# A change to a kernel

A Trainium2 kernel in raw Bass. Each change is traced through the code before it is run; then its result is given, and at the end why.

## The inputs

From the reference program:

~~~python
kernel_name = 'mk_perceiver_d1_seqx_r2_ca53b5'
~~~

The reference program's inputs, by name, type and shape:

~~~text
x: float32 [8, 64, 512]
ctx_1024: float32 [8, 1601, 512]
mask_BxS2_ik0: int32 [8, 1601]
L0_xattn_q_w: float32 [512, 512]
L0_xattn_q_b: float32 [512]
L0_xattn_k_w: float32 [512, 512]
L0_xattn_k_b: float32 [512]
L0_xattn_v_w: float32 [512, 512]
L0_xattn_v_b: float32 [512]
L0_attn_W_q: float32 [512, 512]
L0_ffn_gate_w: float32 [512, 8]
L0_ffn_gate_b: float32 [8]
L0_ffn_w1: float32 [8, 512, 2048]
L0_ffn_b1: float32 [8, 2048]
L0_ffn_w2: float32 [8, 2048, 512]
L0_ffn_b2: float32 [8, 512]
~~~

## The kernel

This version passes the check below. Parts that the changes do not touch are left out, as marked.

~~~python
from contextlib import ExitStack
import concourse.bass as bass
from concourse import mybir
ALU = mybir.AluOpType
ACT = mybir.ActivationFunctionType
AX = mybir.AxisListType
F32 = mybir.dt.float32
F32R = mybir.dt.float32r
BF16 = mybir.dt.bfloat16
I32 = mybir.dt.int32
U32 = mybir.dt.uint32
P = 128
BANK = 512
B, S, D = 8, 64, 512
LASTB = B - 1
T = B * S
TT = T // P
C = D // P
# ... lines 19 to 24 left out
NKC = 4
LKP = LK + LK % 2
CC = KP // NKC
E, F = 8, 2048
LASTE = E - 1
NP = F // 512
FC = 4
SLOTS = 176
ST = 2
TAIL = SLOTS - P
HALF = P // 2
BLOCKS = -(-T // SLOTS)
CAP = BLOCKS * SLOTS
HI, LO_TAIL, LO_MAIN = slice(0, SLOTS), slice(P + HALF, P + HALF + TAIL), slice(2 * P, 3 * P)
SCALE = float(HD) ** -0.5
EPS = 1e-5
BK = 96
B_HI, B_LO, B_HI2 = slice(0, E), slice(32, 32 + E), slice(64, 64 + E)
LOWEST = -3.0e38
def steps_of(last):
    steps = []
    for h in range(2):
        v = [("v", h, j) for j in range((KT + 1) // 2)]
        k = [] if h and last else [("k", 1 - h, j) for j in range(2 * NKC)]
        pairs = [[("s", 4 * h + 2 * i + rt, j) for rt in range(2)] for i in range(2) for j in range(NKC)]
        s = [sum(pairs[low:high], []) for low, high in SCORE_WINDOWS]
        e = [("e", 4 * h + r, 0) for r in range(4)]
# ... lines 52 to 61 stand in the diff
            a, r = [("a", 0, j) for j in range(EARLY)], [("r", 0, j) for j in range(EARLY)]
            steps += k[:1] + e[3:] + a[:1] + k[1:2] + r[:1] + a[1:2] + k[2:3] + r[1:2] + a[2:] + k[3:4] + r[2:] + k[4:5] + [("l", 0, 0)] + k[5:6]
        else:
            steps += k[:1] + e[3:] + k[1:6]
# ... lines 66 to 72 stand in the diff
STEPS = [steps_of(False), steps_of(True)]
ITEMS = [[s for s in steps if s[0] in "vskanq"] for steps in STEPS]
KV = [[s for s in items if s[0] in "kv"] for items in ITEMS]
NW = len(ITEMS[0])
NKV = len(KV[0])
FIRST_K = 2 * NKC
FIRST_C, REST_C = slice(0, C // 2), slice(C // 2, C)
# ... lines 80 to 86 stand in the diff
COPIED.insert(COPIED.index("turn1_3"), "turn1_3a")
def filled(name):
    return FILLED.index(name) + 1
def copied(name):
    return COPIED.index(name) + 1
TURNED_BY = [2, TPH + 2, 2 * TPH]
FIRST_TURNS = [(2, 3), (TPH + 2, TPH + 3)]
NEXT_TURNS = {1: (4, 5), 3: (6, 7), 5: (8,), 8: (11, 12), 10: (13,)}
PAIR_OF = [2, 2, 2, 0, 1, 2, 0, 1, 2, 1, 2, 0, 1, 2]
def turns(step):
    if step[0] not in "tw":
        return range(0)
    base, stage = 2 * TPH * (step[1] // 2), 0 if step[0] == "t" else 1 + step[1] % 2
    return range(base + (TURNED_BY[stage - 1] if stage else 0), base + TURNED_BY[stage])
def count(b, last, step):
    return NW * b + FIRST_K + ITEMS[last].index(step) + 1
def keys(k):
    return slice(KC * k, KC * (k + 1) if k < NKC - 1 else LKP)
def wide(bank, k):
    return bank[:, 0:keys(k).stop - KC * k]
def spare(step):
    return step[0] == "v"
RING = [[s for s in items if not spare(s)] for items in ITEMS]
def value_parts(vv, j, n):
    return [[vv[:, 2 * j:2 * j + n, :, rt, rt if hi else 1 - rt, :] for rt in range(2)] for hi in (True, False)]
def by_pair(bank, n):
    return [bank[:, 0:n * 2 * P].rearrange("p (n g r d) -> p n g r d", n=n, g=2, r=2)[:, :, :, rt, :] for rt in range(2)]
def ring_banks(last):
    banks, scored, others, late = [], 0, 0, False
    for kind, a, j in STEPS[last]:
        if kind == "s":
# ... lines 118 to 128 stand in the diff
BANKS = [ring_banks(False), ring_banks(True)]
def bank_of(last, step):
    return step[2] % 2 if spare(step) else BANKS[last][RING[last].index(step)]
def before_bank(b, last, step):
    q = RING[last].index(step)
    bank = BANKS[last][q]
    mine = [m for m in range(q) if BANKS[last][m] == bank]
    if mine:
        return count(b, last, RING[last][mine[-1]])
    other = max(m for m in range(len(RING[0])) if BANKS[0][m] == bank)
    return NW * b + FIRST_K + max(ITEMS[0].index(RING[0][other]) + 1 - NW, min(bank - 3, 0))
def before_pair(b, last, pair, weighed):
    earlier = STEPS[last][:STEPS[last].index(weighed)]
    return count(b, last, [m for m in earlier if m in RING[last] and bank_of(last, m) // 2 == pair][-1])
def pt_before(j):
    last = j - PTD if j >= PTD else max(m for m in range(NPT) if m % PTD == j) - NPT
    return last + 1 + PTD
def layer(nc, x, ctxT, mask, qwT, kwT, vwT, wqT, bias3, v_b, gate_w, gate_b, w1, b1, w2, b2, out):
    with ExitStack() as top:
        def sem(name):
            return top.enter_context(nc.semaphore(name))
        def sb(stack, name, shape, dt):
            return stack.enter_context(nc.sbuf_tensor(name, shape, dt))
        x_rows = nc.dram_tensor("x_rows", (E * CAP, D), F32).ap()
# ... lines 153 to 155 left out
        pairs = [top.enter_context(nc.psum_tensor(n, [P, 2, BANK], F32)) for n in ("work01", "work23", "ptp01", "ptp2_pv")]
        work = [pairs[i // 2][:, i % 2] for i in range(4)]
# ... lines 158 to 160 left out
        ring = work + sums
# ... lines 162 to 172 left out
        with ExitStack() as m:
# ... lines 174 to 185 left out
            smx = sb(m, "smx", [P, 8, NKC], F32)
# ... lines 187 to 197 left out
        with ExitStack() as m:
            hT = sb(m, "hT", [P, C, T], F32)
# ... lines 200 to 220 left out
            before = sb(m, "before", [P, P], BF16)
# ... lines 222 to 257 left out
        wq2 = raw[:].rearrange("p a c n -> p (a c n)")[:, 0:C * D].rearrange("p (c n) -> p c n", c=C)
# ... lines 259 to 283 left out
        w_full = sem("work_bank_full")
        kv_hi = sem("keys_values_hi")
        w_free = sem("work_bank_drained")
# ... lines 287 to 299 left out
        m_full, m_out = sem("mid_psum_full"), sem("mid_psum_copied")
# ... lines 301 to 326 left out
        turn_banks = [work[1], work[2], yb[2], work[3]]
        def sum_parts():
            halves = [slice(2 * HD * rt, 2 * HD * (rt + 1)) for rt in range(2)]
            return [(halves[rt], halves[1 - rt], slice(rt * 2 * P, (rt + 1) * 2 * P)) for rt in range(2)]
        def turned_block(j, units):
            jj = j % (2 * TPH)
# ... lines 333 to 340 left out
        last_banks = [yb[2], yb[3], work[0], work[1]]
# ... lines 342 to 353 left out
        def _(sp):
            def load_chunk(b, k, first=False):
                if not first:
                    own(sp, c_lo, NKC * b + k - 1)
# ... lines 358 to 364 left out
            def load_kw(h):
                cols = slice(h * D // 2, (h + 1) * D // 2)
# ... lines 367 to 369 left out
            for cs, kw_sem, c_sem in ((FIRST_C, ld_kw0, ld_c0), (REST_C, ld_kw[0], ld_raw[0])):
                rows = slice(cs.start * P, cs.stop * P)
# ... lines 372 to 390 left out
            for b in range(LASTB):
                for k in range(NKC):
                    load_chunk(b + 1, k)
                first_rows(b)
                own(sp, pt_full, NPT * b + 3 * TPH)
                load_mask(b + 1)
            first_rows(LASTE)
            sp.wait_ge(c_lo, NKC * B)
            sp.dma_start(wq2, wqT.rearrange("(c p) n -> p c n", p=P)).then_inc(ld2[1], 16)
            sp.wait_ge(w_free, count(LASTB, 1, ("v", 1, TPH - 1)))
            sp.dma_start(b1r[:], b1.rearrange("e (k j) -> (e k) j", j=P)).then_inc(ld2[4], 16)
# ... lines 402 to 426 left out
            def expert(ph, e, fresh=False, last=False):
                for p in range(NP):
                    if p < NP - 1:
                        load_w1(ph, e, p + 1, fresh and p == 0)
                    elif not last:
                        load_w1(ph, e + 1, 0)
                    load_w2(ph, e, p, fresh and p < 2)
                    if p == (2 if fresh else 1) and not last:
                        if fresh:
# ... lines 436 to 456 left out
        def _(pool):
# ... lines 458 to 466 left out
            def ctx_lo(b, k):
                own(pool, c_hi, NKC * b + k + 1)
                sl = slice(k * CC, (k + 1) * CC)
                pool.tensor_tensor(cx[1][:, :, sl], raw[:, k % 2], cx[0][:, :, sl].bitcast(F32),
                                   ALU.subtract).then_inc(c_lo, 1)
            def group_rows(b, g):
# ... lines 473 to 475 left out
                for a in range(HPC):
                    rows, cols = slice(HD * a, HD * (a + 1)), slice(S * (a % 2), S * (a % 2 + 1))
                    low = slice(P + S * (a % 2), P + S * (a % 2 + 1))
# ... lines 479 to 482 left out
            pool.wait_ge(c_lo, NKC)
            for b in range(B):
                group_rows(b, 0)
                group_rows(b, 1)
                if b < LASTB:
                    for k in range(NKC):
# ... lines 489 to 497 left out
            pool.wait_ge(c_lo, NKC * B)
# ... lines 499 to 540 left out
        def _(act):
            def copy(dst, src, signal):
                act.activation(dst, src, ACT.Copy).then_inc(signal, 1)
            def ctx_hi(b, k):
                act.wait_ge(ld_raw[k % 2], 16 * (2 * b + k // 2 + 1))
                copy(cx[0][:, :, k * CC:(k + 1) * CC], raw[:, k % 2], c_hi)
# ... lines 547 to 550 left out
            def key_hi(h, j, bank):
                k, m = j // 2, j % 2
                act.activation(kk[0][:, m, keys(k)], wide(work[bank], k), ACT.Identity,
                               bias=biasT[:, C + 2 * h + m:C + 2 * h + m + 1]).then_inc(kv_hi, 1)
            def kv_item(b, last, step):
                kind, h, j = step
                bank = bank_of(last, step)
                act.wait_ge(w_full, count(b, last, step))
                if kind == "k":
                    key_hi(h, j, bank)
                else:
                    n = min(2, KT - 2 * j)
                    src = by_pair((ptp if spare(step) else work)[bank], n)
# ... lines 564 to 566 left out
            def first_keys(js):
                for j in js:
                    act.wait_ge(w_full, j + 1)
# ... lines 570 to 574 left out
            first = slice(0, D // 2)
# ... lines 576 to 583 left out
            ctx_hi(0, 1)
            act.wait_ge(t_out, 1)
            first_keys(range(0, 2))
            ctx_hi(0, 2)
            root(1, range(TT))
            first_keys(range(2, 4))
            ctx_hi(0, 3)
# ... lines 591 to 604 left out
                act.wait_ge(t_full, C + 2 + c)
                act.activation(qT[:, c], yb[c][:], ACT.Identity, bias=biasT[:, c:c + 1]).then_inc(q_done, 1)
                if c == 1:
                    act.wait_ge(ld_kw[1], 16)
                    copy(kw[0][:, :, D // 2:D], kwraw[:], w_hi)
            def exponentials(b, r):
                act.wait_ge(nmx_done, 8 * b + r + 1)
                row = pr[:, r % 4, 0:LKP]
                total = rsum[:, b, r:r + 1] if isinstance(b, int) else rsum[:, bass.ds(b, 1), r]
                act.activation(row, row, ACT.Exp, bias=nmx[:, r:r + 1], accum_out=total).then_inc(exp_done, 1)
            def pt_item(b, last, j):
                act.wait_ge(pt_full, NPT * b + j + (2 if j % (2 * TPH) == 0 else 1))
                act.wait_ge(pt_used, NPT * b + pt_before(j))
                n = min(2, KT - 2 * (j % TPH))
                copy(pt_part(last, j, n, 0), turned_block(j, 2 * n), pt_hi)
            def fold(b, g):
                act.wait_ge(pt_used, NPT * b + TPH * (g + 1) + PTD)
                act.wait_ge(att_rows, 4 * b + g)
                for rows, others, cols in sum_parts():
                    act.activation(folded[rows, 0], sums[0][rows, cols], ACT.Copy).then_inc(folded_done, 1)
                    act.activation(folded[rows, 1], sums[0][others, cols], ACT.Copy).then_inc(folded_done, 1)
            LAST_READ = {(CC * (k + 1) - 1) // (2 * P): k for k in range(NKC)}
            def body(b, last=False):
                for step in STEPS[last]:
# ... lines 629 to 638 stand in the diff
                        fold(b, a)
                    if kind == "l":
                        root(2, range(EARLY))
            for b in range(LASTB):
                body(b)
            body(LASTB, True)
            act.wait_ge(pt_hi, NPT * B)
            act.sem_inc(att_over, 1)
            act.activation(stat[:, 60:61], ones[:, 0:1], ACT.Sqrt)
            def w1_part(ph, e, p, fresh=False):
                s, n = p % 2, e + E * ph
                act.wait_ge(ld_w1[s], 16 * (2 * n + p // 2 + 1))
                if not fresh:
                    act.wait_ge(h_full, FC * (NP * n + p - 1))
                copy(w1s[0][:, s], w1raw[:, s], w1_hi)
            def w2_part(ph, e, p, fresh=False):
                s, n = p % 2, e + E * ph
                act.wait_ge(ld_w2[s], 16 * (2 * n + p // 2 + 1))
                if not fresh:
                    act.wait_ge(p2_used, NP * n + p - 1)
                copy(w2s[0][:, s], w2raw[:, s], w2_hi)
            def turned(k, t, bank):
                act.wait_ge(m_full, filled(f"turn{k}_{t}"))
                copy(hT[:, :, t * P:(t + 1) * P], bank[:].rearrange("p (c n) -> p c n", c=C), m_out)
            def early_query(m_):
                act.wait_ge(m_full, filled(f"q0_{m_}"))
                copy(gT[:, m_, MINE], work[m_ - 1][:, MINE], m_out)
            def tokens_hi(t):
                act.wait_ge(ln2, TT + t + 1)
# ... lines 668 to 679 stand in the diff
            act.wait_ge(m_full, filled("q1a"))
            copy(gT[:, 0:2, EARLY * P:T], work[3][:, 0:2 * P].rearrange("p (c n) -> p c n", c=2), m_out)
            root(4, range(EARLY))
            act.wait_ge(m_full, filled("q1"))
            copy(gT[:, 2:C, EARLY * P:T], work[0][:, 2 * P:C * P].rearrange("p (c n) -> p c n", c=2), m_out)
            for t in range(EARLY):
                tokens_hi(t)
            for t in range(EARLY):
                if t == EARLY - 1:
                    root(5, range(EARLY, TT))
                turned(1, t, turn_banks[t])
            tokens_hi(EARLY)
            act.wait_ge(m_full, filled(f"turn1_{EARLY}"))
            for cs in (slice(0, 2), slice(2, C)):
                copy(hT[:, cs, EARLY * P:T], turn_banks[EARLY][:, cs.start * P:cs.stop * P].rearrange(
                    "p (c n) -> p c n", c=2), m_out)
            w2_part(0, 0, 1, True)
            def gathered(n):
                for i in range(2):
                    act.wait_ge(xg_full, 2 * n + i + 1)
                    copy(xg[:, 2 * i:2 * i + 2, 0], yb[2 + i][:, 0:2 * SLOTS].rearrange("p (c n) -> p c n", c=2), xg_hi)
            def outputs(ph, e):
                o = scattered(ph, e)
                if isinstance(o, int) and o == 0:
# ... lines 704 to 720 left out
            def expert(ph, e, fresh=False, first=False, last=False):
                n = e + E * ph
                def low_part(p, f):
                    c = FC * (NP * n + p) + f
                    act.wait_ge(h_full, c + 1)
                    if not (fresh and p == 0):
# ... lines 727 to 729 left out
                    act.activation(hf[:, f], work[f][:, SLOTS:2 * SLOTS], ACT.Identity, bias=bias).then_inc(h_part, 1)
                def hidden_hi(p, f):
                    act.wait_ge(h_sum, FC * (NP * n + p) + f + 1)
                    if f == 0 and not (fresh and p < 2):
                        act.wait_ge(p2_used, NP * n + p - 1)
                    act.activation(hs[:, p % 2, f, HI], hf[:, f], ACT.Relu).then_inc(h_hi, 1)
                for p in range(NP):
                    if p == NP - 1 and not last:
                        w1_part(ph, e + 1, 0)
                    if p < NP - 1 and not (fresh and p == 0):
                        w1_part(ph, e, p + 1)
                    if not (fresh and p < 2):
                        w2_part(ph, e, p)
# ... lines 743 to 770 left out
        def _(pe):
# ... lines 772 to 774 left out
                    for i, j in PASSES:
                        last = pe.matmul(dst, lhs(i, c), rhs(j, c), start=(c == 0 and (i, j) == (0, 0)),
                                         stop=(c == n - 1 and (i, j) == (1, 0)))
                return last
            def plain(dst, lhs, rhs, n=C):
                for c in range(n):
                    last = pe.matmul(dst, lhs(c), rhs(c), start=(c == 0), stop=(c == n - 1))
                return last
            pe.wait_ge(consts, 3)
            pe.wait_ge(ld_b, 16)
            pe.transpose(pv[:, 0:3 * C], brow[:], ident[0:3 * C, 0:3 * C]).then_inc(t_full, 1)
            def key_item(b, h, j, bank):
                k, m = j // 2, j % 2
                if m == 0:
                    pe.wait_ge(c_lo, NKC * b + k + 1)
                products(wide(bank, k), lambda i, c: kw[i][:, c, (2 * h + m) * P:(2 * h + m + 1) * P],
                         lambda i, c: cx[i][:, c, keys(k)]).then_inc(w_full, 1)
            def value_item(h, j, bank):
                for n in range(min(2, KT - 2 * j)):
                    kt = 2 * j + n
                    last = products(bank[:, n * 2 * P:(n + 1) * 2 * P],
                                    lambda i, c: cx[i][:, c, kt * P:(kt + 1) * P],
                                    lambda i, c: vw[i][:, c, h * 2 * P:(h + 1) * 2 * P])
                last.then_inc(w_full, 1)
            def score_pair(b, last, a, k):
                cc, both = (a % 4) // 2, [("s", a + rt, k) for rt in range(2)]
                if a % 4 == 0 and k == 0:
                    pe.wait_ge(qbd_done, (2 * b + a // 4 + 1) * 2 * HPC)
                pe.wait_ge(w_free, before_bank(b, last, both[1]))
                if bank_of(last, both[0]) == 4:
                    pe.wait_ge(pv_free, 4 * b + 2 * (a // 4) + 1)
                for i, j in PASSES:
                    for rt in range(2):
                        rows = slice(2 * HD * rt, 2 * HD * (rt + 1))
                        ins = pe.matmul(wide(ring[bank_of(last, both[rt])], k), qbd[i][rows, cc, :],
                                        kk[j][rows, cc, keys(k)], start=(i, j) == (0, 0), stop=(i, j) == (1, 0))
                        if (i, j) == (1, 0):
                            ins.then_inc(w_full, 1)
            def turn_rows_of(t, bank):
                for c in range(C):
                    last = pe.transpose(bank[:, c * P:(c + 1) * P], qT[:, c, t * P:(t + 1) * P], ident[:])
                return last
            def turn_tile(t, bank):
                for c in range(C):
                    last = pe.transpose(bank[:, c * P:(c + 1) * P], hn[:, t, c * P:(c + 1) * P], ident[:])
                return last
            def early_query(m_, bank):
                return plain(bank[:, MINE], lambda c: wq2[:, c, m_ * P:(m_ + 1) * P], lambda c: hT[:, c, MINE])
            def item(b, last, step):
                kind, a, k = step
                bank = (ptp if spare(step) else ring)[bank_of(last, step)]
                if kind == "s":
                    if a % 2 == 0:
                        score_pair(b, last, a, k)
                    return
                if not spare(step):
                    pe.wait_ge(w_free, before_bank(b, last, step))
                elif k >= 2:
                    pe.wait_ge(w_free, count(b, last, ("v", a, k - 2)))
                if kind == "k":
                    key_item(b + 1 if a == 0 else b, a, k, bank)
                elif kind == "v":
                    value_item(a, k, bank)
                elif kind == "a":
                    pe.wait_ge(att_rows, 4 * EARLY_B)
                    turn_rows_of(k, bank).then_inc(w_full, 1)
                elif kind == "n":
                    pe.wait_ge(ln2, k + 1)
# ... lines 843 to 853 stand in the diff
                    for ready in READY[i, j]:
                        pe.wait_ge(ready[half], 1)
                    for m in range(2):
                        for c in range(cs.start, cs.stop):
                            first, final = c == 0 and (i, j) == PASSES[0], c == C - 1 and (i, j) == PASSES[-1]
                            last = pe.matmul(work[m][:, 0:KC], kw[i][:, c, m * P:(m + 1) * P], cx[j][:, c, 0:KC],
                                             start=first, stop=final)
                            if final:
                                last.then_inc(w_full, 1)
            for j in range(2, 4):
                key_item(0, 0, j, work[j])
            for j in range(4, 6):
                pe.wait_ge(w_free, j - 3)
                key_item(0, 0, j, work[j % 4])
            pe.wait_ge(ln1, TT)
            pe.wait_ge(t_out, 1)
            for c in range(C):
                for t in range(TT):
                    last = pe.transpose(yb[c][:, t * P:(t + 1) * P], hn[:, t, c * P:(c + 1) * P], ident[:])
                last.then_inc(t_full, 1)
            for j in range(6, FIRST_K):
                pe.wait_ge(w_free, j - 3)
                key_item(0, 0, j, work[j % 4])
            Q_READY = {(0, 0): [(q_hi, 1), (t_out, C + 1)], (1, 0): [(q_lo, 1)], (0, 1): [(xt_lo, C)]}
            pe.wait_ge(xt_lo, 1)
# ... lines 879 to 885 left out
            for m_ in range(1, C):
                products(yb[m_][:], lambda i, c: qw[i][:, c, m_ * P:(m_ + 1) * P],
# ... lines 888 to 890 left out
            def turn(b, last, j):
                g, jj, first = j // TPH, j % (2 * TPH), 2 * (j % TPH)
                h, pair = g // 2, PAIR_OF[jj]
                if jj == 0:
                    pe.wait_ge(w_free, count(b, last, ("v", h, TPH - 1)))
                if jj == 2:
                    pe.wait_ge(pt_lo, NPT * b + j + PTD)
                if jj in (3, 4):
                    pe.wait_ge(w_free, before_pair(b, last, pair, ("w", 2 * h, 0)))
                elif jj == 11:
                    pe.wait_ge(w_free, before_pair(b, last, pair, ("w", 2 * h + 1, 0)))
                elif jj > 4:
                    owner = max(i for i in range(jj) if PAIR_OF[i] == pair)
                    pe.wait_ge(pt_lo, NPT * b + 2 * TPH * h + owner + 1 + PTD)
                if j % TPH == 0:
# ... lines 906 to 908 left out
                for u in range(units):
                    n, rt = u // 2, u % 2
                    for a in range(2):
                        rows = slice(S * a, S * (a + 1))
                        ins = pe.transpose(block[:, a, u], pr[rows, (2 * g + rt) % 4, (first + n) * P:(first + n + 1) * P],
                                           ident[rows, rows])
                ins.then_inc(pt_full, 1)
            def weigh(b, last, j):
                g, first = j // TPH, 2 * (j % TPH)
                pe.wait_ge(pt_lo, NPT * b + j + 1 + PTD)
                if j % (2 * TPH) == 0:
# ... lines 920 to 922 left out
                if j % (2 * TPH) == 0:
                    pe.wait_ge(w_free, before_pair(b, last, 2, ("w", g, 0)))
                for n in range(min(2, KT - first)):
                    kt = first + n
                    for rt in range(2):
                        for a in range(2):
                            rows = slice(S * a, S * (a + 1))
                            ins = pe.matmul(sums[a][:, rt * 2 * P:(rt + 1) * 2 * P],
# ... lines 931 to 933 left out
                ins.then_inc(pt_used, 1)
            def weighted(b, last, g):
                base = 2 * TPH * (g // 2)
                for jj in FIRST_TURNS[g % 2]:
                    turn(b, last, base + jj)
                for jj in range(TPH * (g % 2), TPH * (g % 2 + 1)):
                    weigh(b, last, base + jj)
                    for later in NEXT_TURNS.get(jj, ()):
                        turn(b, last, base + later)
            def body(b, last=False):
                for step in STEPS[last]:
                    if step[0] == "w":
                        weighted(b, last, step[1])
                    elif step[0] == "t":
                        for j in turns(step):
                            turn(b, last, j)
                    elif step[0] in "vskanq":
                        item(b, last, step)
            for b in range(LASTB):
                body(b)
            body(LASTB, True)
            pe.sem_inc(att_over, 1)
            def self_scores(t, bank):
                plain(bank[:, 0:P], lambda c: hT[:, c, t * P:(t + 1) * P],
                      lambda c: gT[:, c, t * P:(t + 1) * P]).then_inc(m_full, 1)
            def self_values(t, bank):
                pe.wait_ge(pre_done, 2 * (t + 1))
                pe.matmul(bank[:], pre[:, t], hn[:, t], start=True, stop=True).then_inc(m_full, 1)
            def gate_columns(c):
                return gw[:, c:c + 1, :].broadcast_to([P, P // E, E])
            def logits(t):
                pe.wait_ge(m_out, copied(f"turn1_{t}"))
# ... lines 966 to 980 stand in the diff
            for t in range(EARLY):
                self_scores(t, work[t])
            self_values(0, yb[0])
            self_values(1, yb[3])
            self_values(2, yb[2])
            pe.wait_ge(m_out, copied("turn0_3"))
            for bank, ms in ((work[3], range(0, 2)), (work[0], range(2, C))):
                for m_ in ms:
                    last = plain(bank[:, m_ * P:(m_ + 1) * P], lambda c: wq2[:, c, m_ * P:(m_ + 1) * P],
                                 lambda c: hT[:, c, EARLY * P:T])
                last.then_inc(m_full, 1)
            for c in range(C):
                if c % 2 == 0:
                    pe.wait_ge(m_out, copied("q1" if c else "q1a"))
                last = pe.matmul(yb[1][:, 0:P], hT[:, c, EARLY * P:T], gT[:, c, EARLY * P:T],
                                 start=(c == 0), stop=(c == C - 1))
            last.then_inc(m_full, 1)
            self_values(EARLY, yb[1])
            for t in range(EARLY):
                pe.wait_ge(ln2, TT + t + 1)
                turn_tile(t, turn_banks[t]).then_inc(m_full, 1)
            pe.wait_ge(ld2[2], 16)
            for t in range(EARLY):
                last = logits(t)
            last.then_inc(m_full, 1)
            pe.wait_ge(ln2, TT + EARLY + 1)
            turn_tile(EARLY, turn_banks[EARLY]).then_inc(m_full, 1)
            def earlier_tokens(ts, bank):
# ... lines 1009 to 1012 left out
                last.then_inc(m_full, 1)
# ... lines 1014 to 1026 left out
            def last_logits(cs):
                for c in cs:
                    if c % 2 == 0:
                        pe.wait_ge(m_out, copied(f"turn1_{EARLY}" if c else f"turn1_{EARLY}a"))
                    last = pe.matmul(yb[1][:, EARLY * P:T], hT[:, c, EARLY * P:T], gate_columns(c),
# ... lines 1032 to 1041 left out
            earlier_tokens(range(EARLY), work[1])
            last_logits(range(2, C)).then_inc(m_full, 1)
# ... lines 1044 to 1046 left out
            earlier_tokens(range(EARLY, TT), work[2])
# ... lines 1048 to 1053 left out
            last.then_inc(m_full, 1)
# ... lines 1055 to 1094 left out
            def last_second():
                s, n, p = (NP - 1) % 2, LASTE, NP - 1
                pe.wait_ge(w2_lo, NP * n + p + 1)
                for f in range(FC):
                    pe.wait_ge(h_lo, FC * (NP * n + p) + f + 1)
                    for lhs, w in ((slice(0, P), 0), (slice(0, P), 1), (LO_MAIN, 0)):
# ... lines 1101 to 1108 left out
            def hidden(n, p, fresh=False):
                s = p % 2
                pe.wait_ge(w1_lo, NP * n + p + 1)
                for f in range(FC):
                    if not fresh:
                        pe.wait_ge(h_sum, FC * (NP * n + p) + f - 3)
                    for c in range(C):
                        if p == 0 and f == 0 and c % 2 == 0:
                            pe.wait_ge(xg_lo, 2 * n + c // 2 + 1)
                        pe.matmul(work[f][:, 0:2 * SLOTS], w1s[0][:, s, c, f * P:(f + 1) * P],
                                  xg[:, c].rearrange("p i n -> p (i n)"), start=c == 0, stop=False)
                        last = pe.matmul(work[f][:, 0:SLOTS], w1s[1][:, s, c, f * P:(f + 1) * P], xg[:, c, 0],
                                         start=False, stop=c == C - 1)
                    last.then_inc(h_full, 1)
            def second(ph, e, p):
                s, n = p % 2, e + E * ph
                fresh = p == 0 and isinstance(n, int) and n == 0
                if not fresh:
# ... lines 1127 to 1133 left out
                for f in range(FC):
                    pe.wait_ge(h_lo, FC * (NP * n + p) + f + 1)
                    if fresh:
# ... lines 1137 to 1145 left out
            def biases(ts):
                pe.wait_ge(cwT_done, 1)
                pe.wait_ge(b2_lo, 1)
                for t in ts:
                    if t >= 2:
                        pe.wait_ge(y_out, t - 1)
                    pe.matmul(yb[2 + t % 2][:], cwT[:, t * P:(t + 1) * P], b2s[:], start=True, stop=True).then_inc(m_full, 1)
            def turn_rows():
                for t in range(TT):
                    last = pe.transpose(yb[2][0:E, t * P:(t + 1) * P], place[:, t, 0:E], ident[:])
                last.then_inc(m_full, 1)
# ... lines 1157 to 1159 left out
                last.then_inc(m_full, 1)
# ... lines 1161 to 1208 left out
        def _(dve):
            steps = [0]
            def step(ins):
                ins.then_inc(chain, 1)
                steps[0] += 1
            def join():
                dve.wait_ge(chain, steps[0])
# ... lines 1216 to 1221 left out
            def norm_weights(o, ts, meanwhile=()):
# ... lines 1223 to 1232 left out
                for ins in (lambda: dve.reciprocal(y, root),
# ... lines 1234 to 1237 left out
                    step(ins())
# ... lines 1239 to 1250 left out
            def key_lo(h, j, bank):
# ... lines 1252 to 1254 left out
                dve.scalar_tensor_tensor(out=kk[1][:, m, sl], in0=wide(work[bank], k),
                                         scalar=biasT[:, col:col + 1], in1=kk[0][:, m, sl].bitcast(F32),
                                         op0=ALU.add, op1=ALU.subtract).then_inc(w_free, 1)
# ... lines 1258 to 1261 left out
            first = slice(0, D // 2)
# ... lines 1263 to 1270 left out
            def first_ctx_lo(k):
                dve.wait_ge(c_hi, k + 1)
                sl = slice(k * CC, (k + 1) * CC)
# ... lines 1274 to 1284 left out
            def query_blocks(b, h):
                def parts(a):
                    rows = slice(HD * a, HD * (a + 1))
                    cols = slice((a % 2) * S, (a % 2 + 1) * S)
                    tok = slice(b * S, (b + 1) * S) if isinstance(b, int) else bass.ds(b * S, S)
# ... lines 1290 to 1297 left out
            def row_weights(ts):
                bs = slice(2 * ts.start, 2 * ts.stop)
# ... lines 1300 to 1315 left out
            def item(b, last, step):
                kind, a, k = step
                bank = (ptp if spare(step) else ring)[bank_of(last, step)]
                if kind in "kv":
                    dve.wait_ge(kv_hi, NKV * b + FIRST_K + KV[last].index(step) + 1)
                if kind == "k":
                    key_lo(a, k, bank_of(last, step))
                elif kind == "v":
# ... lines 1324 to 1327 left out
                    dve.tensor_tensor(lo[1], src[1], hi[1].bitcast(F32), ALU.subtract).then_inc(w_free, 1)
                elif kind == "a":
                    dve.wait_ge(w_full, count(b, last, step))
                    scaled(k, bank).then_inc(w_free, 1)
                elif kind == "n":
                    dve.wait_ge(w_full, count(b, last, step))
                    dve.tensor_copy(hT[:, :, k * P:(k + 1) * P], bank[:].rearrange("p (c n) -> p c n", c=C)
                                    ).then_inc(w_free, 1)
                elif kind == "q":
                    dve.wait_ge(w_full, count(b, last, step))
                    dve.tensor_copy(gT[:, k, MINE], bank[:, MINE]).then_inc(w_free, 1)
                elif kind == "s":
                    own(dve, w_full, count(b, last, step))
                    sl = keys(k)
                    dve.tensor_tensor_reduce(pr[:, a % 4, sl], wide(bank, k), negmask[:, sl], SCALE, LOWEST,
                                             ALU.add, ALU.max, smx[:, a, k:k + 1]).then_inc(w_free, 1)
                    if k == NKC - 1:
                        dve.wait_ge(w_free, count(b, last, step))
# ... lines 1346 to 1350 left out
            def pt_item(b, last, j):
                dve.wait_ge(pt_hi, NPT * b + j + (2 if j % (2 * TPH) == 0 else 1))
                n = min(2, KT - 2 * (j % TPH))
                dve.tensor_tensor(pt_part(last, j, n, 1), turned_block(j, 2 * n), pt_part(last, j, n, 0).bitcast(F32),
                                  ALU.subtract).then_inc(pt_lo, 1)
            def group_out(b, g):
                for half, (rows, others, cols) in enumerate(sum_parts()):
# ... lines 1358 to 1360 left out
                    ins = dve.tensor_tensor(folded[rows, 1], sums[1][others, cols], folded[rows, 1], ALU.add)
                ins.then_inc(pv_free, 1)
            def last_rows():
                tok = slice(LASTB * S, T)
                dve.wait_ge(pv_free, 4 * B + 1)
                dve.tensor_tensor(summed, folded[:, 0], folded[:, 1], ALU.add).then_inc(sums_done, 1)
                dve.wait_ge(sums_done, 4 * B)
                for a in range(HPC):
                    rows, cols = slice(HD * a, HD * (a + 1)), slice(S * (a % 2), S * (a % 2 + 1))
                    low = slice(P + S * (a % 2), P + S * (a % 2 + 1))
                    ins = dve.tensor_tensor(qT[rows, 3, tok], summed[rows, cols], summed[rows, low], ALU.add)
                ins.then_inc(att_rows, 1)
            def body(b, last=False):
                for step in STEPS[last]:
                    kind, a, j = step
                    for i in turns(step):
                        pt_item(b, last, i)
                    if last and step == ("w", 3, 0):
                        row_weights(range(EARLY, TT))
                    if kind == "w":
                        group_out(b, a)
                    if last and step == ("v", 0, 1):
                        row_weights(range(EARLY))
                    if kind == "r":
                        dve.wait_ge(w_free, count(b, last, ("a", 0, j)))
                        dve.wait_ge(vb_done, TT)
                        residual(j)
                    if kind == "l":
                        norm_weights(2, range(EARLY))
                    if kind == "m":
# ... lines 1391 to 1399 stand in the diff
            for j in range(2, 4):
                first_key(j)
            first_ctx_lo(3)
            for j in range(4, 6):
                first_key(j)
            dve.wait_ge(q_hi, 1)
            dve.tensor_tensor(qw_lo[:], qwraw[:], qw_hi[:].bitcast(F32), ALU.subtract).then_inc(q_lo, 1)
            for c in range(C):
                dve.wait_ge(t_out, c + 2)
                dve.tensor_tensor(xnT[1][:, c], yb[c][:], xnT[0][:, c].bitcast(F32), ALU.subtract).then_inc(xt_lo, 1)
            for j in range(6, FIRST_K):
                first_key(j)
            weight_lo(2, [w[:].rearrange("p (a b) n -> p a b n", a=2) for w in vw], vwraw)
            dve.wait_ge(consts, 6)
            dve.wait_ge(q_done, 2)
            query_blocks(0, 0)
            weight_lo(3, [w[:, :, D // 2:D] for w in kw], kwraw[:])
            convert_mask(0)
            dve.wait_ge(q_done, C)
            dve.sem_inc(pt_lo, PTD)
            dve.sem_inc(pv_free, 1)
            dve.wait_ge(mask_done, 1)
            for b in range(LASTB):
                body(b)
# ... lines 1424 to 1427 left out
            dve.wait_ge(m_full, filled("att3"))
# ... lines 1429 to 1437 left out
            def w2_part(n, p):
                s = p % 2
                dve.wait_ge(w2_hi, NP * n + p + 1)
                dve.tensor_tensor(w2s[1][:, s], w2raw[:, s], w2s[0][:, s].bitcast(F32),
                                  ALU.subtract).then_inc(w2_lo, 1)
            def add(t, bank):
                dve.wait_ge(m_full, filled(f"own{t}"))
# ... lines 1445 to 1447 left out
            def blocks(t, bank):
                dve.wait_ge(m_full, filled(f"pre{t}"))
                for a in range(2):
                    r = slice(S * a, S * (a + 1))
# ... lines 1452 to 1454 left out
            for t in range(EARLY):
                blocks(t, work[t])
# ... lines 1457 to 1466 left out
            def choose(ts, bank, name):
                r = slice(ts[0], ts[-1] + 1)
                dve.wait_ge(m_full, filled(name))
# ... lines 1470 to 1485 left out
            def picks(ts, bank, name, done):
                r = slice(ts[0], ts[-1] + 1)
                dve.wait_ge(m_full, filled(name))
# ... lines 1489 to 1496 left out
            choose(range(EARLY), work[0], "logits0")
            dve.wait_ge(x_hi, TT)
            dve.tensor_tensor(xn[1][:, EARLY], hn[:, EARLY], xn[0][:, EARLY].bitcast(F32), ALU.subtract).then_inc(last_x_lo, 1)
            picks(range(EARLY), work[1], "earlier0", 1)
            choose(range(EARLY, TT), yb[1], "logits1")
            dve.tensor_tensor(wts[:, 0], top8[:, :, 1], top8[:, :, 0], ALU.subtract).then_inc(gate_diff, 1)
            picks(range(EARLY, TT), work[2], "earlier1", 2)
# ... lines 1504 to 1540 left out
            def biases(ts):
                for t in ts:
                    dve.wait_ge(m_full, filled(f"b2_{t}"))
# ... lines 1544 to 1567 left out
            def turned_rows():
                dve.wait_ge(m_full, filled("places"))
                step(dve.tensor_copy(placeT[:], yb[2][0:E, :]))
                dve.wait_ge(m_full, filled("weights"))
# ... lines 1572 to 1583 left out
                                              op0=ALU.mult, op1=ALU.add))
                join()
                step(dve.tensor_tensor(wk[:], wts[:, 2:4], ours[:], ALU.mult))
                step(dve.tensor_tensor(y_f[:], y_f[:], ours[:], ALU.mult))
                join()
                dve.tensor_copy(y_i[:], y_f[:]).then_inc(wk_done, 1)
            def w2_rows(f):
                if f == 0:
                    dve.wait_ge(w2_hi, 1)
                dve.tensor_tensor(w2s[1][:, 0, f], w2raw[:, 0, f], w2s[0][:, 0, f].bitcast(F32), ALU.subtract
                                  ).then_inc(w2_first if f < FC - 1 else w2_lo, 1)
            def expert(ph, e, fresh=False, first=False, last=False):
                n = e + E * ph
                def summed_up(p, f):
                    dve.wait_ge(h_part, FC * (NP * n + p) + f + 1)
                    dve.tensor_tensor(hf[:, f], work[f][:, 0:SLOTS], hf[:, f], ALU.add).then_inc(h_sum, 1)
                def hidden_lo(p, f):
                    dve.wait_ge(h_hi, FC * (NP * n + p) + f + 1)
                    for lo, part in ((LO_MAIN, slice(0, P)), (LO_TAIL, slice(P, SLOTS))):
                        ins = dve.scalar_tensor_tensor(out=hs[:, p % 2, f, lo], in0=hf[:, f, part], scalar=0.0,
                                                       in1=hs[:, p % 2, f, part].bitcast(F32), op0=ALU.max,
                                                       op1=ALU.subtract)
                    ins.then_inc(h_lo, 1)
                for p in range(NP):
                    if p == NP - 1 and not last:
# ... lines 1609 to 1616 stand in the diff
                            gathered(n + 1)
                        if f:
                            hidden_lo(p, f - 1)
# ... lines 1620 to 1625 stand in the diff
                        else:
                            output_rows(e - 1)
                    if p == 0 and isinstance(n, int) and n == 0:
                        choice_weights()
                    if p == 1 and isinstance(n, int) and n == 0:
                        turned_rows()
                    if p == 2 and isinstance(n, int) and n == 0:
                        slot_numbers()
                    if p == 0 and isinstance(n, int) and n == 1:
                        biases(range(0, 2))
                    if p == 1 and isinstance(n, int) and n == 1:
                        biases(range(2, TT))
                    if p == 1 and ph and not first:
                        add_outputs(scattered(ph, e) - 1, e - 1)
                    if p == 1 and (ph or last):
                        row(e)
                    if p == 2 and (ph or last):
                        puts(ph, scattered(ph, e))
                    if p == 3 and last and not ph:
                        add_rows()
            def experts(ph):
                if ph:
                    w1_part(E * ph, 0)
                    gathered(E * ph)
                expert(ph, 0, ph == 0, first=True)
# ... lines 1651 to 1672 left out
            dve.wait_ge(m_full, filled("total"))
# ... lines 1674 to 1678 left out
def kernel(**inputs):
# ... lines 1680 to 1686 left out
    arrays = {
# ... lines 1688 to 1693 left out
        "w1": a("L0_ffn_w1"), "b1": a("L0_ffn_b1"), "w2": a("L0_ffn_w2"), "b2": a("L0_ffn_b2"),
# ... lines 1695 to 1697 left out
    args = [nc.dram_tensor(n, v.shape, mybir.dt.from_np(v.dtype), kind="ExternalInput").ap()
            for n, v in arrays.items()]
    out = nc.dram_tensor("out", (T, D), F32, kind="ExternalOutput").ap()
# ... lines 1701 to 1703 left out
~~~

## The check

Each version is built for the chip and then run in the instruction-level simulator with its race detector on. The run must end, and the outputs must be finite and agree with the reference within bounds. A version can fail by a data race, a semaphore race, a deadlock, NaN or inf, wrong values, a read of memory that it has not written, or a refusal by the build. The simulator fills memory that was never written with NaN and refuses most reads of bytes that still belong to an earlier tile.

## Change 1, to the kernel above

~~~diff
--- before.py
+++ after.py
@@ -52,10 +52,10 @@
         t, w = [("t", 2 * h, 0)], [("w", 2 * h, 0), ("w", 2 * h + 1, 0)]
         if h and last:
             norms = [("m", 0, j) for j in range(EARLY)]
-            steps += s[0] + v[0:1] + norms[0:1] + v[1:2] + norms[1:2] + v[2:3] + s[1] + e[0:1] + v[3:4] + e[1:2] + v[4:5]
-            steps += norms[2:] + v[5:] + s[2] + t
             turned, queried = [("n", 0, j) for j in range(EARLY)], [("q", 0, m) for m in range(EARLY_Q)]
-            steps += e[2:] + turned + w[:1] + queried + w[1:]
+            steps += s[0] + v[0:1] + norms[0:1] + v[1:2] + norms[1:2] + v[2:3] + s[1] + e[0:1] + v[3:4] + norms[2:] + e[1:2]
+            steps += v[4:5] + turned[:2] + v[5:6] + turned[2:] + v[6:] + s[2][:4] + t + s[2][4:] + e[2:]
+            steps += queried[:2] + w[:1] + queried[2:] + w[1:]
             continue
         steps += s[0] + v[0:3] + s[1] + e[0:1] + v[3:4] + e[1:2] + v[4:] + s[2] + t + e[2:3]
         if last:
@@ -66,7 +66,7 @@
         steps += w[:1] + k[6:] + w[1:]
     return steps
 EARLY = TT - 1
-EARLY_Q = 1
+EARLY_Q = 3
 EARLY_B = 2 * EARLY
 MINE = slice(0, EARLY * P)
 SCORE_WINDOWS = [(0, 2), (2, 5), (5, 2 * NKC)]
@@ -80,7 +80,7 @@
 NPT = 2 * (KT + 1)
 PTD = 4
 TPH = KT // 2 + 1
-FILLED = (["q0_1", "att3", "b1", "q0_2", "q0_3", "turn0_3", "pre0", "pre1", "pre2", "own0", "own1", "own2", "q1a", "q1", "pre3",
+FILLED = (["q0_3", "att3", "b1", "turn0_3", "pre0", "pre1", "pre2", "own0", "own1", "own2", "q1a", "q1", "pre3",
            "own3", "turn1_0", "turn1_1", "turn1_2", "logits0", "turn1_3", "earlier0", "logits1", "earlier1", "total", "places", "weights",
            "b2_0", "b2_1", "b2_2", "b2_3"])
 COPIED = [n for n in FILLED if n[:4] == "turn" or n[0] == "q" or n == "b1"]
@@ -118,11 +118,13 @@
             banks.append(scored)
             scored, others, late = scored + 1, 0, False
             continue
-        scored = 0
+        if kind in "vkanq":
+            scored = 0
         if kind == "w":
             others, late = 0, True
         elif kind in "kanq":
             plain = others % 4 if others < 4 or last else 2 + others % 2
+            plain = 2 * j % 4 if kind == "q" else plain
             banks.append(2 if last and (kind, j) == ("k", 5) else plain)
             others += 1
     return banks
@@ -629,10 +631,12 @@
                     kind, a, j = step
                     if kind in "kv":
                         kv_item(b, last, step)
-                    if kind == "v" and a == 1 and j in LAST_READ and not last:
+                    if kind == "v" and a == 1 and j in LAST_READ and j < TPH - 1 and not last:
                         ctx_hi(b + 1, LAST_READ[j])
                     if kind == "e":
                         exponentials(b, a)
+                    if step == ("e", 7, 0) and not last:
+                        ctx_hi(b + 1, LAST_READ[TPH - 1])
                     for j in turns(step):
                         pt_item(b, last, j)
                     if kind == "w":
@@ -668,12 +672,10 @@
                 copy(xn[0][:, t], hn[:, t], x_hi)
             act.wait_ge(att_over, 4)
             w1_part(0, 0, 0, True)
-            early_query(1)
+            early_query(C - 1)
             act.wait_ge(m_full, filled("b1"))
             copy(b1T[:], pv[:, 0:P], m_out)
             root(3, range(EARLY, TT))
-            for m_ in range(2, C):
-                early_query(m_)
             turned(0, EARLY, yb[1])
             w2_part(0, 0, 0, True)
             w1_part(0, 0, 1, True)
@@ -843,11 +845,8 @@
                     turn_tile(k, bank).then_inc(w_full, 1)
                 elif kind == "q":
                     pe.wait_ge(ld2[1], 16)
-                    for t in range(EARLY):
-                        pe.wait_ge(w_free, count(b, last, ("n", 0, t)))
-                        tokens = slice(t * P, (t + 1) * P)
-                        ins = plain(bank[:, tokens], lambda c: wq2[:, c, k * P:(k + 1) * P], lambda c: hT[:, c, tokens])
-                    ins.then_inc(w_full, 1)
+                    pe.wait_ge(w_free, count(b, last, ("n", 0, EARLY - 1)))
+                    early_query(k, bank).then_inc(w_full, 1)
             READY = {(0, 0): ((kw0_hi, w_hi), (c0_hi, c_hi)), (0, 1): ((c0_lo, c_lo),), (1, 0): ((kw0_lo, w_lo),)}
             for i, j in PASSES:
                 for half, cs in enumerate((FIRST_C, REST_C)):
@@ -966,15 +965,13 @@
                 bank = work[0] if t < EARLY else yb[1]
                 return plain(bank[:, t * P:(t + 1) * P], lambda c: hT[:, c, t * P:(t + 1) * P], gate_columns)
             pe.wait_ge(w_free, count(LASTB, 1, ITEMS[1][-1]))
-            early_query(1, work[0]).then_inc(m_full, 1)
+            early_query(C - 1, work[2]).then_inc(m_full, 1)
             pe.wait_ge(pt_lo, NPT * B + PTD)
             pe.wait_ge(att_rows, 4 * B)
             turn_rows_of(EARLY, yb[0]).then_inc(m_full, 1)
             pe.wait_ge(ld2[4], 16)
             pe.wait_ge(pv_free, 4 * B + 1)
             pe.transpose(pv[:, 0:P], b1r[:], ident[:]).then_inc(m_full, 1)
-            for m_ in range(2, C):
-                early_query(m_, work[m_ - 1]).then_inc(m_full, 1)
             pe.wait_ge(ln2, TT)
             turn_tile(EARLY, yb[1]).then_inc(m_full, 1)
             pe.wait_ge(m_out, copied("q0_3"))
@@ -1391,9 +1388,9 @@
                         normed(xs, hn, ln2, j)
                     if kind in "vskanq":
                         item(b, last, step)
-                    if step == ("s", 3, NKC - 1):
+                    if step == ("k", 1, 3):
                         query_blocks(b, 1)
-                    if step == ("s", 7, NKC - 1) and not last:
+                    if step == ("k", 0, 3):
                         query_blocks(b + 1, 0)
                 if not last:
                     convert_mask(b + 1)
@@ -1609,8 +1606,6 @@
                         w1_part(n + 1, 0)
                     if p < NP - 1 and not (fresh and p == 0):
                         w1_part(n, p + 1)
-                    if not (fresh and p == 0):
-                        w2_part(n, p)
                     for f in range(FC):
                         summed_up(p, f)
                         if f == FC - 1 and p == NP - 1 and not last:
@@ -1620,6 +1615,8 @@
                         if fresh and p == 0:
                             w2_rows(f)
                     hidden_lo(p, FC - 1)
+                    if not (fresh and p == 0):
+                        w2_part(n, p)
                     if p == 0 and not first:
                         if ph:
                             outputs(scattered(ph, e) - 1)
~~~

### Trace

1. The hunks in order.
 - `steps_of`, last half: score window `s[2]` is split around `t`, the `n` turns move ahead of `s[2]`, and the `q` items are spread around `w`.
 - `EARLY_Q` goes 1 to 3, and `FILLED` loses `q0_1`, `q0_2`.
 - `ring_banks`: `scored` resets only on `vkanq`, and `q` takes bank `2 * j % 4`.
 - ACT body: the context chunk tied to value item 6 moves to after `("e", 7, 0)`.
 - ACT tail: `early_query(C - 1)` only.
 - PE `q` item: one wait and one `early_query`. PE tail: `early_query` into `work[2]`.
 - DVE: `query_blocks` triggers move to `("k", 1, 3)` and `("k", 0, 3)`.
 - DVE expert: `w2_part` moves behind `hidden_lo`.

2. Sizes. `PAIR_OF` has 14 entries, matching turns 0..13, so TPH = 7. `("v", 1, TPH - 1)` must exist, so there are 7 value items and KT = 13. `EARLY = TT - 1` = 3. Windows (0,2),(2,5),(5,8) give `s[0]` 4 steps, `s[1]` 6, `s[2]` 6. The last half 1 becomes:
 s4,0 s5,0 s4,1 s5,1 | v0 m0 v1 m1 v2 | s4,2 s5,2 s4,3 s5,3 s6,0 s7,0 | e4 v3 m2 e5 v4 n0 n1 v5 n2 v6 | s6,1 s7,1 s6,2 s7,2 | t | s6,3 s7,3 | e6 e7 q0 q1 w2 q2 w3.

3. Ring banks by hand for that order. `s[0]` takes 0..3. The v items reset `scored`, so `s[1]` takes 0..5: s4,2=0, s5,2=1, s4,3=2, s5,3=3, s6,0=4, s7,0=5. Each score sets `others` to 0. Then n0 has others 0, bank 0; n1 has bank 1; n2 has bank 2 (`others % 4`, since others < 4). v6 resets `scored`, so s6,1=0, s7,1=1, s6,2=2, s7,2=3. `t` no longer resets, so s6,3=4 and s7,3=5. q0=0, q1=2, q2=0.

4. Does the new reset rule merge windows elsewhere? Halves end `w[:1] + k[6:] + w[1:]`; the k items reset `scored` before the next `s[0]`. Windows inside a half are separated by v items. Closed by `if kind in "vkanq"`.

5. Is q2 in bank 0 safe from the turns of w2, and are later turns safe from q2? `weigh` of jj=6 waits `pt_lo` of turn 6, the last user of pair 0 in w2; turns 7 and 8 sit in pairs 1 and 2. Turn 11, pair 0, waits `before_pair(b, last, pair, ("w", 2 * h + 1, 0))`, which finds q2. Turns 3 and 4 wait for q0 (pair 0) and q1 (pair 1). This closes.

6. Do the scores that follow the moved n items wait for their banks? `score_pair` has one bank wait per pair: `pe.wait_ge(w_free, before_bank(b, last, both[1]))`. It looks up only the second bank of the pair; the first bank relies on the order in which earlier users drain.
 - Pair s6,1/s7,1 (banks 0,1): `both[1]` is bank 1, whose last earlier user is n1. The count of n1 also covers n0, as `w_free` counts DVE items in order.
 - Pair s6,2/s7,2 (banks 2,3): `both[1]` is bank 3, whose last earlier user is s5,3. That count lies well before n2, and the wait is already met.
 - s6,2 writes bank 2, whose last user is n2. Its reader is on DVE: `dve.tensor_copy(hT[:, :, k * P:(k + 1) * P], bank[:]...).then_inc(w_free, 1)` with k=2.

7. Does another PE wait cover n2's drain before s6,2? PE runs n2, v6, s6,1/s7,1, s6,2/s7,2.
 - v6 waits `count(b, last, ("v", a, k - 2))`, which is v4, before n0 in `ITEMS`.
 - The pair in banks 0,1 waits for n1. After n1 the DVE still has v5 and then n2 to finish, two increments more.
 - The `qbd_done` wait applies only when `a % 4 == 0 and k == 0`; here a = 6.
 - The `pv_free` wait applies only to bank 4.
 - `pe.wait_ge(ln2, k + 1)` is before n2's own transposes and concerns `hn`, not the copy out of bank 2.
 - The first PE wait that includes n2 through `w_free` is that of `t`: `count(b, last, ("v", h, TPH - 1))`, i.e. v6, and it comes after s6,2/s7,2.
 So nothing orders PE's start matmul into `work[2]` after DVE's copy of n2 out of `work[2]`. The Trainium skill's PSUM page warns that a TensorE write against a VectorE read of one bank and quadrant is not arbitrated, raises a collision and spoils the reader.

8. Was this shape covered earlier? At the start of half 1 in the last body, k5 is put in bank 2 while k4 has bank 3, a similar inversion, but there the first pair's bank 1 was last used by k7, later than both, so its wait covers bank 2. In the new order bank 1's last user, n1, is earlier than n2. The exposure therefore comes from the move of `turned` ahead of `s[2]`.

9. `query_blocks(b, 1)` after `("k", 1, 3)` is emitted later than s3,3 was consumed, so scores of half 0 have read `qbd`; half 1's scores still wait `qbd_done`. The body of `query_blocks` is partly left out. No printed wait is broken.

10. Context chunk: `LAST_READ` with 13 key tiles (CC 416) is {1:0, 3:1, 4:2, 6:3}, so `LAST_READ[TPH - 1]` is chunk 3. It is issued after e7, later than v6 and ahead of k6, which first waits on `NKC * b + 4`. It closes for reuse of `cx[0]`.

11. Tail: PE fills q0_3, att3, b1, turn0_3, matching `FILLED`; ACT copies q0_3 from `work[m_ - 1]` = `work[2]`, the bank PE writes. Pair 1's last turn, 12, was drained by `weigh`'s `pt_lo` wait. It closes.

12. DVE `w2_part(n, p)` behind `hidden_lo`: `summed_up` and `hidden_lo` need `h_part` and `h_hi`, neither taken from `w2_lo` on the printed lines; the start of `second` is left out, so this stays unjudged.

13. Ranking. The build has no visible obstacle, and no cyclic wait appears up to the last body. The first fault met is PE's s6,2 write to bank 2 unordered with DVE's n2 read. It exists on every schedule as a missing order. Forecast: a data race in PSUM.

Verdict before the run: it fails with a data race (chance of passing: 7 in 100).

### Result

The version failed with a data race.

~~~text
PsumBankConflict: PSUM bank conflict (core 0): DVE READ(work23) and the earlier PE WRITE(work23) both use PSUM bank 2, partitions 0-31, and nothing orders them: the earlier instruction is PE instruction #8000 and engine DVE is only synchronized with PE instructions through #7979.
Prior Instruction I-13429 :  PE Matmult out=[dt.float32@work23_set:[[1024, 128], [1, 400]]] in=[dt.float32r@kk_lo_set+2402:[[3204, 64], [1, 400]], dt.float32r@qbd_hi_set+128:[[256, 64], [1, 128]]] start_tensor_calc=False stop_tensor_calc=False tile_size=(64, 128) tile_position=(0, 0) 
Current Instruction I-19279 : DVE TensorCopy wait:S[work_bank_full]>=495 out=[dt.float32@hT_set+256:[[2048, 128], [512, 4], [1, 128]]] in=[dt.float32@work23_set:[[1024, 128], [1, 512]]]  update:S[work_bank_drained]++1
~~~

## Trying a fix

Steps 6 and 7 found this. `kk_lo_set+2402` is the key slice of s6,2, PE #8000 in bank 2; `S[work_bank_full]>=495` is n2 (442 + 53). The pair waits for 487, s5,3. It must wait for both banks' drains, keeping the new order.

~~~diff
--- before.py
+++ after.py
@@ -803,5 +803,5 @@
                 if a % 4 == 0 and k == 0:
                     pe.wait_ge(qbd_done, (2 * b + a // 4 + 1) * 2 * HPC)
-                pe.wait_ge(w_free, before_bank(b, last, both[1]))
+                pe.wait_ge(w_free, max(before_bank(b, last, one) for one in both))
                 if bank_of(last, both[0]) == 4:
                     pe.wait_ge(pv_free, 4 * b + 2 * (a // 4) + 1)
~~~

The wait for s6,2/s7,2 rises from 487 to 495, so DVE has read n2 before PE writes bank 2. DVE drains n2 before it needs any later score, so no cycle arises; other pairs also wait only for earlier items. The count and bank totals stay. The remaining risk is a fault the first one hid: early `hT` writes over memory in use, the moved `query_blocks`, or `w2_part` against left-out lines. Chance of passing: 80 in 100.

The patched version passed the check.

The pass confirms that waiting for the later of the two banks' drains closes the conflict; the patched version was not run on a chip. The patch cures the fault and undoes nothing of change 1. It gives up PE's overlap of s6,2/s7,2 with the copy of n2. The run clears the risks named in the forecast for this check only: the `hT`, `query_blocks` and `w2_part` edits rest partly on left-out lines, and none was tested alone.

## Why change 1 failed

A wait on one bank of a pair covers the other only if the other's last user drains no later; the counts in the code show this. Before change 1 the n turns followed every score of the half, so no score pair had to wait for them.

A run on a chip could go wrong too: by the Trainium skill's PSUM page, a TensorE write meeting a VectorE read in one bank and quadrant collides and can spoil the data. A write landing first would overwrite 400 of the 512 columns of n2.

The trace in hindsight. Steps 6 and 7 decided it: the single wait looks up `both[1]` alone, and no other PE wait before s6,2 reaches n2. Each body before the last has 62 items, so with the 8 first keys the count stands at 442 when the last body starts; n1 is then 493 and v4, for which v6 waits, is 491. Both fall short of n2. The bank lists of step 3 hold. Step 9 (the body of `query_blocks`) and step 12 (the start of `second`) rested on left-out lines; the patched version keeps both edits and passes, which settles those doubts for the check only. The trace named no second fault, and the run showed none.

To carry over. When a reordering puts new users into a ring of PSUM banks, check every bank a paired write touches against its own last reader: a wait taken for one bank of the pair covers the other only if that bank's last reader comes no later.
